# A change to a kernel

A Trainium2 kernel in Tile. Each change is traced through the code before it is run; then its result is given, and at the end why.

## The kernel

This version passes the check below. Parts that the changes do not touch are left out, as marked.

~~~python
from contextlib import ExitStack
import concourse.bass as bass
import concourse.tile as tile
from concourse import mybir
from concourse.masks import make_identity
from concourse._compat import with_exitstack
F32 = mybir.dt.float32
BF16 = mybir.dt.bfloat16
AF = mybir.ActivationFunctionType
ALU = mybir.AluOpType
AX = mybir.AxisListType
PSUM = bass.MemoryType.PSUM
P = 128
C = 64
HALF = 64
W = 128
ROWS = 4
N = ROWS * W
NCH = HALF // ROWS
DI = 128
DS = 16
DTR = 4
KC = 4
DEPTH = 2
HID = 170
REST_HID = HID - P
EPS = 1e-5
T = 1024
NT = 2 * NCH * N // T
PAD = KC - 1
G = 4
U = G * G
PW = W + 2
FEED, SCAN, MID, PROD, EXP, DECAY, REST = range(7)
IMAGE = 4 * NT * U
FRONT_STEP, MIX_STEP, FFN_STEP = 24, 13, 24
FRONT_AT, MIX_AT, FFN_AT = 593, 992, 1204
SILU, SOFTPLUS, GELU = 11, 18, 11
FIRST_FRONT_AT = -199
LAST_MIX_STEP, LAST_MIX_AT, LAST_FFN_STEP, LAST_FFN_AT = 16, 826, 8, 1084
PAIRS = (
    ((0, 0), (1, 0), (2, 0), (3, 0), (2, 1), (3, 1), (0, 1), (1, 1)),
    ((2, 0), (3, 0), (0, 0), (1, 0), (0, 1), (1, 1), (2, 1), (3, 1)),
)
@with_exitstack
def kernel_body(ctx: ExitStack, tc: tile.TileContext, a: dict, out: bass.AP):
    nc = tc.nc
    x = a["x"]
    B = x.shape[0]
    def logs_and_exps():
        nc.scalar.preload_act_table_set("natural_log_exp_and_others")
    def row(v):
        return v.rearrange("(c o) -> c o", o=1)
    wp = ctx.enter_context(tc.tile_pool(name="weights", bufs=1))
    def const(shape, name, dt=F32):
        return wp.tile(shape, dt, tag=name, name=name)
    dramp = ctx.enter_context(tc.tile_pool(name="spill", bufs=1, space=bass.MemoryType.DRAM))
    def dram(shape, name):
        return dramp.tile(shape, F32, tag=name, name=name + "_dram")
    def image(name):
        return dram([C, PW * PW + PW], name)
    def pixels(img):
        return img[:, 0 : PW * PW].rearrange("c (r w) -> c r w", w=PW)
    def clear(img, lo=0, hi=PW + 1):
        nc.sync.dma_start(
            img.rearrange("c (r w) -> c r w", w=PW)[:, lo:hi],
            zero.rearrange("c (o w) -> c o w", o=1).to_broadcast([C, hi - lo, PW]),
        )
    x_img, xm_img, xn_img = image("x"), image("xm"), image("xn")
    dw_img = [image(f"dw{i}") for i in range(2)]
    def copy_x(b, i):
        r = W // NCH
        nc.sync.dma_start(pixels(x_img)[:, 1 + r * i : 1 + r * i + r, 1 : W + 1], x[b, :, r * i : r * i + r, :])
    zero = const([C, PW], "zero")
# ... lines 75 to 118 left out
    wo = const([P, DEPTH, 2, 2, C], "wo")
    nc.gpsimd.memset(wo, 0.0)
    a_neg = const([P, DEPTH, 2, G, G], "a_neg")
    cbias = const([P, DEPTH, 2], "cbias")
# ... lines 123 to 133 left out
    FRONT_W, MIX_W, FFN_W = 6 * 32 + P, 12 * C, 18 * P + 2 * C + P + 2 * 9
    w_dram = [dram([P, n], f"w{i}") for i, n in enumerate((FRONT_W, MIX_W, FFN_W))]
    def front_weights(t):
        v = t[:, 0 : 6 * 32].rearrange("p (i r m) -> p i r m", i=2, m=32)
        return v[:, 0], v[:, 1], t[:, 6 * 32 : FRONT_W]
    def mix_weights(t):
        v = t[:, 0:MIX_W].rearrange("p (w i r m) -> p w i r m", w=2, i=2, m=C)
        return [(v[:, w, 0], v[:, w, 1]) for w in range(2)]
    def ffn_weights(t):
        v = t[:, 0 : 18 * P].rearrange("p (i r g m) -> p i r g m", i=2, r=3, m=P)
        o = 18 * P + 2 * C
        return v[:, 0], v[:, 1], t[:, o - 2 * C : o - C], t[:, o - C : o], t[0:C, o : o + P], t[:, o + P : FFN_W]
    with tc.tile_pool(name="wspill", bufs=1) as fp, tc.tile_pool(name="wprep", bufs=2) as pp, \
            tc.tile_pool(name="wps", bufs=4, space=PSUM) as pps:
        with tc.manual_schedule():
            wt = [fp.tile([P, n], F32, tag=f"w{i}", name=f"w{i}") for i, n in enumerate((FRONT_W, MIX_W, FFN_W))]
# ... lines 150 to 152 left out
            def twice(src, n, m, k=1):
                t = pp.tile([n, k, 2, m], F32, tag=f"twice{k * m}", name="twice")
                nc.vector.tensor_copy(t[:, :, 0, :], src.rearrange("n (m k) -> n k m", k=k))
                nc.scalar.copy(t[:, :, 1, :], src.rearrange("n (m k) -> n k m", k=k))
                return t.rearrange("n k h m -> n k (h m)")
            def turned(lhsT, rhs, m, n):
                t = pps.tile([P, N], F32, tag="wps", name="turned")
                nc.tensor.matmul(t[0:m, 0:n], lhsT, rhs, start=True, stop=True)
                return t
            def to_blocks(dst, t, k, n):
                half = dst.shape[1] // 2
                nc.vector.tensor_copy(dst[0:k, 0:n], t[0:k, 0:n])
                nc.scalar.copy(dst[k : 2 * k, half : half + n], t[k : 2 * k, 0:n])
            def by_taps(rows, taps, n, k):
                m = rows.shape[1]
                t = pp.tile([P, k, m], F32, tag=f"taps{k}", name="taps")
                nc.vector.tensor_tensor(
                    t[0:n], rows.rearrange("n (o m) -> n o m", o=1).to_broadcast([n, k, m]),
                    taps.rearrange("n (k o) -> n k o", o=1).to_broadcast([n, k, m]), ALU.mult,
                )
                return t[0:n]
            logs_and_exps()
            w1n = pp.tile([32, C * 9], F32, tag="w1n", name="w1n")
            nc.sync.dma_start(w1n, a["L0_conv_w1"].rearrange("o c i j -> o (c i j)"))
            resn = pp.tile([C, C * 9], F32, tag="resn", name="resn")
            nc.sync.dma_start(resn, a["L1_conv_resconv_w"].rearrange("o c i j -> o (c i j)"))
            dw2n = pp.tile([P, 9], F32, tag="dw2n", name="dw2n")
# ... lines 180 to 183 left out
            w2n = pp.tile([9, 32], F32, tag="w2n", name="w2n")
            nc.sync.dma_start(w2n, a["L0_conv_w2"].rearrange("o c i j -> o (c i j)"))
            dw1n = pp.tile([C, C], F32, tag="dw1n", name="dw1n")
            nc.sync.dma_start(dw1n, a["L1_conv_dw1_w"].rearrange("o c i j -> o (c i j)"))
            outn = pp.tile([C, HID], F32, tag="outn", name="outn")
# ... lines 189 to 192 left out
            for part in ((0, 0, 0, P), (1, 0, HID, P), (2, 0, HID + P, REST_HID), (2, C, P, REST_HID)):
                _, _, r0, n = part
                fn = pp.tile([P, C], F32, tag="fn", name="fn", bufs=4)
                nc.sync.dma_start(fn[0:n, :], fw[r0 : r0 + n, :])
                fdn = pp.tile([P, 9], F32, tag="fdn", name="fdn", bufs=4)
# ... lines 198 to 202 left out
            both = pp.tile([P, C], F32, tag="both", name="both", bufs=1)
# ... lines 204 to 248 left out
            sel_d = fp.tile([P, G, P], F32, tag="sel_d", name="sel_d")
            negmask = fp.tile([P, G], F32, tag="negmask", name="negmask")
# ... lines 251 to 259 left out
            for l in range(DEPTH):
                nw = pp.tile([P, 1], F32, tag="nw", name="nw")
                for h in range(2):
                    nc.sync.dma_start(nw[h * C : (h + 1) * C, :], row(a["L1_conv_m_norm_w"][l]))
                inx = pp.tile([DI, C], F32, tag="inx", name="inx")
                nc.sync.dma_start(inx, a["L1_conv_in_proj_w"][l, 0:DI, :])
                inz = pp.tile([DI, C], F32, tag="inz", name="inz")
# ... lines 267 to 270 left out
                on = pp.tile([C, DI], F32, tag="on", name="on")
# ... lines 272 to 277 left out
                for d in range(2):
                    cw = pp.tile([DI, KC], F32, tag="cw", name="cw")
# ... lines 280 to 286 left out
                    xdt = pp.tile([DTR, DI], F32, tag="xdt", name="xdt")
                    nc.sync.dma_start(xdt, a["L1_conv_xproj_w"][l, d, 0:DTR, :])
                    xbc = pp.tile([2 * DS, DI], F32, tag="xbc", name="xbc")
                    nc.sync.dma_start(xbc, a["L1_conv_xproj_w"][l, d, DTR : DTR + 2 * DS, :])
                    t = turned(xbc, ident[0:32, 0:32], DI, 32)
                    nc.scalar.copy(wbc[:, l, d, :], t[:, 0:32])
                    dtn = pp.tile([DI, DTR], F32, tag="dtn", name="dtn")
                    nc.sync.dma_start(dtn, a["L1_conv_dtproj_w"][l, d])
                    dtt = pp.tile([DTR, DI], F32, tag="dtt", name="dtt")
                    nc.scalar.copy(dtt, turned(dtn, ident, DTR, DI)[0:DTR, 0:DI])
                    nc.scalar.copy(wdt[:, l, d, :], turned(xdt, dtt, DI, DI)[:, 0:DI])
                    al = pp.tile([DI, DS], F32, tag="al", name="al")
                    nc.sync.dma_start(al, a["L1_conv_A_log"][l, d])
                    nc.scalar.activation(al, al, AF.Exp)
                    for g in range(G):
                        t = turned(sel_d[:, g, :], al, P, DS)
                        m = pp.tile([P, G, G], F32, tag="am", name="am")
# ... lines 304 to 312 left out
                    dp = pp.tile([DI, 1], F32, tag="dp", name="dp")
                    nc.sync.dma_start(dp, row(a["L1_conv_Dp"][l, d]))
                    nc.vector.tensor_scalar(dskip[:, l, d, :], ident, dp, None, ALU.mult)
    x1_dram = [dram([NCH, P, N], f"x1{i}") for i in range(2)]
    h0_dram = [dram([NT, P, N], f"h0{i}") for i in range(2)]
    h1_dram = dram([NT, P, N], "h1")
    hn0_dram = [dram([C, NT * T + 2 * PAD], f"hn0{i}") for i in range(2)]
    hn1_dram = dram([C, NT * T + 2 * PAD], "hn1")
    x2_dram = dram([NCH, P, N], "x2")
    yf_dram = dram([NT, DI, T], "yf")
    for t in (*hn0_dram, hn1_dram):
        nc.sync.dma_start(t[:, 0:PAD], zero[:, 0:PAD])
        nc.sync.dma_start(t[:, PAD + NT * T :], zero[:, 0:PAD])
    def first_row(c, h):
        return 2 * ROWS * c + ROWS * h
    steps = {}
    def at(time, phase, fn, *args):
        steps.setdefault((time, phase), []).append((fn, args))
    inp = ctx.enter_context(tc.tile_pool(name="in", bufs=2))
    wk = ctx.enter_context(tc.tile_pool(name="wk", bufs=2))
    sd = ctx.enter_context(tc.tile_pool(name="between", bufs=3, space=bass.MemoryType.DRAM))
    pw = ctx.enter_context(tc.tile_pool(name="ps_w", bufs=1, space=PSUM))
    py = ctx.enter_context(tc.tile_pool(name="ps_y", bufs=1, space=PSUM))
    pm = ctx.enter_context(tc.tile_pool(name="ps_mm", bufs=1, space=PSUM))
    pb = ctx.enter_context(tc.tile_pool(name="ps_bg", bufs=1, space=PSUM))
    pa = ctx.enter_context(tc.tile_pool(name="ps_acc", bufs=1, space=PSUM))
    turn = [0]
    def w_tile(name):
        turn[0] ^= 1
        return pw.tile([P, T], F32, tag=f"w{turn[0]}", name=name)
    def mm_tile(name):
        return pm.tile([P, N], F32, tag="mm", name=name)
    def bg_tile(name):
        return pb.tile([P, N], F32, tag="bg", name=name)
    def acc_tile(name):
        return pa.tile([P, N], F32, tag="acc", name=name)
    def stage(name):
        return wk.tile([P, T], F32, tag="stage", name=name, bufs=2)
    def tmp(name):
        return wk.tile([P, N], F32, tag="tmp", name=name, bufs=12)
    def window(img, name):
        return inp.tile([P, ROWS + 2, PW], F32, tag="win", name=name, bufs=4)
    def load_shifted(dst, img, c, h):
        for i in range(2):
            lo = PW * first_row(c, h) + i
            nc.sync.dma_start(
                dst[C * i : C * i + C].rearrange("p r w -> p (r w)"), img[:, lo : lo + (ROWS + 2) * PW]
            )
    def two_halves(outs, pair, last, wins, part, start=True, stop=True):
        for h, o in enumerate(outs):
            nc.tensor.matmul(
                o, pair[:, part, :], wins[h][:, part : part + ROWS, 0:W], start=start and part == 0, stop=False
            )
        for h, o in enumerate(outs):
            rows, lo = slice(C * h, C * h + C), 2 - h
            nc.tensor.matmul(
                o, last[rows, part, :], wins[h][rows, part : part + ROWS, lo : W + lo],
                start=False, stop=stop and part == 2,
            )
    def load_window(dst, img, c):
        for h in range(2):
            lo = PW * first_row(c, h)
            nc.sync.dma_start(
                dst[C * h : C * h + C].rearrange("p r w -> p (r w)"), img[:, lo : lo + (ROWS + 2) * PW]
            )
    def tap(win, k):
        i, j = divmod(k, 3)
        return win[:, i : i + ROWS, j : j + W]
    def as_rows(ap):
        return ap.rearrange("p (r w) -> p r w", w=W)
    class Norm:
        def means(self, ps, sq):
            self.mp = ps("ms")
            for w in range(ROWS):
                nc.tensor.matmul(
                    self.mp[:, 2 * w : 2 * w + 2], sq[:, W * w : W * w + W], half_mean, start=True, stop=True
                )
        def means_out(self):
            self.r = wk.tile([P, 2 * ROWS], F32, tag="r", name="r", bufs=4)
            nc.scalar.activation(self.r, self.mp[:, 0 : 2 * ROWS], AF.Ln, bias=eps)
            nc.scalar.activation(self.r, self.r, AF.Exp, scale=-0.5)
        def spread(self, ps):
            self.rb = ps("rb")
            for w in range(ROWS):
                for h in range(2):
                    nc.tensor.matmul(
                        self.rb[C * h : C * h + C, W * w : W * w + W],
                        self.r[:, 2 * w + h : 2 * w + h + 1].to_broadcast([P, C]), ident, start=True, stop=True,
                    )
    class Bg:
        weights = None
    def load_weights(i):
        Bg.weights = inp.tile([P, FFN_W], F32, tag="bgw", name="bgw", bufs=1)
        nc.sync.dma_start(Bg.weights[:, 0 : w_dram[i].shape[1]], w_dram[i])
    class Front:
        def __init__(self, b, c):
            self.b, self.c, self.p = b, c, b % 2
            self.n1, self.n2, self.n3 = Norm(), Norm(), Norm()
            self.t, self.wbk, self.alone = {}, {}, False
        def load_xa(self):
            self.xa = [window(x_img, "xa") for h in range(2)]
            for h in range(2):
                load_shifted(self.xa[h], x_img, self.c, h)
        def load_xb(self):
            self.xb = window(x_img, "xb")
            load_window(self.xb, x_img, self.c)
        def hidden(self, i):
            pair, last, _ = front_weights(Bg.weights)
            if i == 0:
                self.hp = acc_tile("hp")
            two_halves([self.hp[32 * h : 32 * h + 32, :] for h in range(2)], pair, last, self.xa, i)
        def hidden_out(self):
            self.ha = tmp("ha")
            nc.scalar.activation(hv[0:64, :], self.hp[0:64, :], AF.Identity, bias=b1)
            nc.scalar.activation(self.ha[0:64, :], self.hp[0:64, :], AF.Abs, bias=b1)
        def logits(self):
            self.lp = bg_tile("lp")
            for r in range(ROWS):
                o = self.lp[:, 18 * r : 18 * r + 18]
                nc.tensor.matmul(o, hv[:, W * r : W * r + W], w2v, start=True, stop=False)
                nc.tensor.matmul(o, self.ha[0:64, W * r : W * r + W], w2a, start=False, stop=True)
        def less_max(self):
            shape = [P, 2 * ROWS, 9]
            lp = self.lp[:, 0 : 18 * ROWS].rearrange("p (g k) -> p g k", k=9)
            mx = wk.tile([P, 2 * ROWS, 1], F32, tag="mx", name="mx", bufs=1)
            nc.vector.tensor_reduce(mx, lp, AX.X, ALU.max)
            self.lg = wk.tile(shape, F32, tag="lg", name="lg", bufs=1)
            nc.vector.tensor_tensor(self.lg, lp, mx.to_broadcast(shape), ALU.subtract)
        def exps(self):
            nc.scalar.activation(self.lg, self.lg, AF.Exp)
        def sums(self):
            self.sm = wk.tile([P, 2 * ROWS, 1], F32, tag="sm", name="sm", bufs=1)
            nc.vector.tensor_reduce(self.sm, self.lg, AX.X, ALU.add)
            nc.vector.reciprocal(self.sm, self.sm)
        def softmax(self):
            nc.gpsimd.tensor_tensor(self.lg, self.lg, self.sm.to_broadcast([P, 2 * ROWS, 9]), ALU.mult)
            self.sp = wk.tile([P, ROWS, 3, 18], BF16, tag="sp", name="sp", bufs=1)
        def piece(self, i):
            nc.scalar.copy(self.sp[:, :, i, :], self.lg.rearrange("p (r h) k -> p r (h k)", h=2))
        def less_piece(self, i):
            lg = self.lg.rearrange("p (r h) k -> p r (h k)", h=2)
            nc.gpsimd.tensor_tensor(lg, lg, self.sp[:, :, i, :], ALU.subtract)
        def turn(self):
            self.tp = pb.tile([54, ROWS, W], BF16, tag="bg", name="tp")
            for r in range(ROWS):
                nc.tensor.transpose(self.tp[:, r, :], self.sp[:, r, :, :].rearrange("p a k -> p (a k)"), identb)
        def turned(self):
            self.wt = wts[self.c % 2]
            nc.scalar.copy(self.wt[0:54, :], self.tp.rearrange("p r w -> p (r w)"))
        def weight(self, k):
            if not self.alone:
                self.wb = bg_tile("wb")
            else:
                if k % 2 == 0:
                    self.wbs = w_tile("wb")
                self.wb = self.wbs[:, N * (k % 2) : N * (k % 2) + N]
            self.wbk[k] = self.wb
            nc.tensor.matmul(self.wb, sel_k[:, k].rearrange("k h c -> k (h c)"), self.wt, start=True, stop=True)
        def weighted(self, k):
            self.t[k] = tmp("t")
            nc.vector.tensor_tensor(as_rows(self.t[k]), tap(self.xb, k), as_rows(self.wbk.pop(k)), ALU.mult)
        def gather(self, k):
            if self.alone and k == 0:
                self.x1 = self.t.pop(k)
            elif self.alone:
                nc.vector.tensor_tensor(self.x1, self.x1, self.t.pop(k), ALU.add)
            if self.alone:
                return
            if k == 0:
                self.acc = acc_tile("acc")
            nc.tensor.matmul(self.acc, ident, self.t.pop(k), start=(k == 0), stop=(k == 8))
        def filtered(self):
            if not self.alone:
                self.x1 = tmp("x1")
                nc.scalar.copy(self.x1, self.acc)
        def store_x1(self):
            nc.sync.dma_start(x1_dram[self.p][self.c], self.x1)
        def centered(self, ps, src):
            self.cp = ps("cp")
            nc.tensor.matmul(self.cp, center, getattr(self, src), start=True, stop=True)
        def centered_out(self):
            self.hc, self.sq = tmp("hc"), tmp("sq")
            nc.scalar.activation(self.sq, self.cp, AF.Square)
            nc.scalar.copy(self.hc, self.cp)
        def scaled(self, norm):
            nc.vector.tensor_tensor(self.hc, self.hc, norm.rb, ALU.mult)
        def first_norm(self):
            self.xn = self.hc
            nc.scalar.activation(self.xn, self.xn, AF.Identity, bias=vec["norm1_b"], scale=vec["norm1_w"])
        def pointwise(self):
            _, _, dw1 = front_weights(Bg.weights)
            self.dp = acc_tile("dwp")
            nc.tensor.matmul(self.dp, dw1, self.xn, start=True, stop=True)
        def pointwise_out(self):
            self.dwt = tmp("dwt")
            nc.scalar.activation(self.dwt, self.dp, AF.Identity, bias=vec["dw1_b"])
        def store_rows(self, img, t):
            for h in range(2):
                r0 = 1 + first_row(self.c, h)
                nc.sync.dma_start(
                    pixels(img)[:, r0 : r0 + ROWS, 1 : W + 1], as_rows(getattr(self, t)[C * h : C * h + C, :])
                )
        def second_norm(self):
            self.h0, self.sq = self.hc, tmp("sq")
            nc.scalar.activation(self.h0, self.h0, AF.Identity, bias=vec["pe_norm_b"], scale=vec["pe_norm_w"])
            nc.scalar.activation(self.sq, self.h0, AF.Square)
        def store_h(self):
            nc.sync.dma_start(h0_dram[self.p][self.c], self.h0)
        def third_norm(self):
            self.hn = tmp("hn")
            nc.vector.tensor_tensor(self.hn, self.h0, self.n3.rb, ALU.mult)
        def store_hn(self):
            for h in range(2):
                lo = PAD + N * (2 * self.c + h)
                nc.sync.dma_start(hn0_dram[self.p][:, lo : lo + N], self.hn[C * h : C * h + C, :])
        def plan(self, a):
            n1, n2, n3 = self.n1, self.n2, self.n3
            b = a - FRONT_STEP
            self.alone = a + FRONT_STEP < -2
            at(b - 5, REST, self.load_xa)
            for i in range(3):
                at(b + 1 + i, REST, self.hidden, i)
            at(b + 6, DECAY, self.hidden_out)
            at(b + 21, REST, self.logits)
            at(b + 23, DECAY, self.less_max)
            at(b + 23, DECAY, self.exps)
            at(b + 25, MID, self.sums)
            at(b + 25, REST, self.softmax)
            for i in range(3):
                at(b + 26 + 2 * i, DECAY, self.piece, i)
                if i < 2:
                    at(b + 27 + 2 * i, REST, self.less_piece, i)
            at(b + 31, REST, self.turn)
            at(b + 32, DECAY, self.turned)
            at(a + 6, REST, self.load_xb)
            for k in range(9):
                t = a + k + (k >= 3)
                at(t + 11, REST, self.weight, k)
                at(t + 12, MID, self.weighted, k)
                at(t + 13, REST, self.gather, k)
            at(a + 23, DECAY, self.filtered)
            at(a + 23, REST, self.store_x1)
            at(a + 23, REST, self.centered, acc_tile, "x1")
            at(a + 24, DECAY, self.centered_out)
            at(a + 25, REST, lambda: n1.means(bg_tile, self.sq))
            at(a + 26, DECAY, n1.means_out)
            at(a + 27, REST, n1.spread, bg_tile)
            at(a + 29, MID, self.scaled, n1)
            at(a + 29, DECAY, self.first_norm)
            at(a + 30, REST, self.pointwise)
            at(a + 31, DECAY, self.pointwise_out)
            at(a + 31, REST, self.store_rows, dw_img[self.p], "dwt")
            at(a + 31, REST, self.centered, acc_tile, "xn")
            at(a + 32, DECAY, self.centered_out)
            at(a + 33, REST, lambda: n2.means(acc_tile, self.sq))
            at(a + 34, DECAY, n2.means_out)
            at(a + 35, REST, n2.spread, acc_tile)
            at(a + 37, MID, self.scaled, n2)
            at(a + 37, DECAY, self.second_norm)
            at(a + 37, REST, self.store_h)
            at(a + 38, REST, lambda: n3.means(bg_tile, self.sq))
            at(a + 39, DECAY, n3.means_out)
            at(a + 47, REST, n3.spread, bg_tile)
            at(a + 49, MID, self.third_norm)
            at(a + 49, REST, self.store_hn)
    def plan_front(b, a):
        for i in range(NCH if b else 0):
            at(a - FRONT_STEP - 24 + i, REST, copy_x, b, i)
        at(a - FRONT_STEP - 3, REST, load_weights, 0)
        for c in range(NCH):
            Front(b, c).plan(a + FRONT_STEP * c)
    class Mix(Front):
        def load_conv(self, img, name, h):
            if h == 0:
                setattr(self, name, [])
            getattr(self, name).append(window(img, name))
            load_shifted(getattr(self, name)[h], img, self.c, h)
        def conv(self, which, win, i):
            pair, last = mix_weights(Bg.weights)[which]
            if i == 0:
                self.cv = acc_tile("cv")
            outs = [self.cv[C * h : C * h + C, :] for h in range(2)]
            two_halves(outs, pair, last, getattr(self, win), i, stop=(which == 0))
        def branch_out(self):
            self.dwv = tmp("dwv")
            nc.scalar.activation(self.dwv, self.cv, AF.Identity, bias=vec["dw2_b"])
        def load_h(self):
            self.h0 = tmp("h0")
            nc.sync.dma_start(self.h0, h0_dram[self.p][self.c])
        def add_h(self):
            nc.tensor.matmul(self.cv, ident, self.h0, start=False, stop=True)
        def load_x1(self):
            self.x1 = tmp("x1")
            nc.sync.dma_start(self.x1, x1_dram[self.p][self.c])
        def times(self):
            nc.vector.scalar_tensor_tensor(self.dwv, self.cv, vec["resconv_b"], self.dwv, ALU.add, ALU.mult)
        def plus(self):
            nc.gpsimd.tensor_tensor(self.x1, self.x1, self.dwv, ALU.add)
        def store_x2(self):
            nc.sync.dma_start(x2_dram[self.c], self.x1)
        def norm(self):
            nc.scalar.activation(self.hc, self.hc, AF.Identity, bias=vec["norm2_b"], scale=vec["norm2_w"])
        def plan(self, a):
            n1 = self.n1
            for h in range(2):
                at(a - 6 + h, REST, self.load_conv, dw_img[self.p], "dww", h)
                at(a - 4 + h, REST, self.load_conv, xm_img, "xmw", h)
            at(a - 1, REST, self.load_h)
            for i in range(3):
                at(a + i, REST, self.conv, 0, "dww", i)
                at(a + 3 + i, REST, self.conv, 1, "xmw", i)
            at(a + 3, DECAY, self.branch_out)
            at(a + 2, REST, self.load_x1)
            at(a + 5, REST, self.add_h)
            at(a + 8, MID, self.times)
            at(a + 8, REST, self.plus)
            at(a + 10, REST, self.store_x2)
            at(a + 10, REST, self.centered, bg_tile, "x1")
            at(a + 11, DECAY, self.centered_out)
            at(a + 12, REST, lambda: n1.means(bg_tile, self.sq))
            at(a + 13, DECAY, n1.means_out)
            at(a + 16, REST, n1.spread, bg_tile)
            at(a + 18, MID, self.scaled, n1)
            at(a + 18, DECAY, self.norm)
            at(a + 18, REST, self.store_rows, xn_img, "hc")
    def plan_mix(b, a, step):
        at(a - 4, REST, load_weights, 1)
        for c in range(NCH):
            Mix(b, c).plan(a + step * c)
    class Ffn:
        def __init__(self, b, c):
            self.b, self.c, self.alone = b, c, b == B - 1
            self.win, self.ga = {}, {}
        def load(self, h):
            if not self.alone:
                self.win[h] = window(xn_img, "fw")
            else:
                if h == 0:
                    self.fw = wk.tile([P, 2, T], F32, tag="bu", name="fw", bufs=4)
                self.win[h] = self.fw[:, h, 0 : (ROWS + 2) * PW].rearrange("p (r w) -> p r w", w=PW)
            load_shifted(self.win[h], xn_img, self.c, h)
        def conv(self, g, part):
            wpair, wlast, _, _, _, _ = ffn_weights(Bg.weights)
# ... lines 656 to 658 left out
            elif part == 0:
                self.p = [acc_tile("fp"), bg_tile("fp")]
            if g == 2:
                self.rest = self.p
# ... lines 663 to 670 left out
            for i in ((0,), (1,), (2,), ())[part]:
                for o, h, m in outs:
                    nc.tensor.matmul(
                        o, wpair[:, i, g, m], self.win[h][:, i : i + ROWS, 0:W], start=(i == 0), stop=False
                    )
            for i in ((), (), (0,), (1, 2))[part]:
                for o, h, m in outs:
                    rows, lo = slice(C * h, C * h + C), 2 - h
                    nc.tensor.matmul(
                        o, wlast[rows, i, g, m], self.win[h][rows, i : i + ROWS, lo : W + lo],
                        start=False, stop=(i == 2),
                    )
        def before_taps(self):
            _, _, _, _, win_b, _ = ffn_weights(Bg.weights)
            self.banks = [acc_tile("f1"), bg_tile("f1"), mm_tile("f1"), py.tile([P, N], F32, tag="y", name="f1")]
            for i, bank in enumerate(self.banks):
                lo = C * (i < 2)
                for h in range(2):
                    r0 = 3 * (i % 2)
                    nc.tensor.matmul(
                        bank[C * h : C * h + C, 0 : 3 * PW], win_b[:, lo : lo + C],
                        self.win[h][0:C, r0 : r0 + 3, :], start=True, stop=True,
                    )
        def before_taps_out(self):
            self.pre = wk.tile([P, 2, T], F32, tag="hs", name="f1", bufs=3)
            for i, bank in enumerate(self.banks):
                lo = 3 * PW * (i % 2)
                nc.scalar.copy(self.pre[:, i // 2, lo : lo + 3 * PW], bank[:, 0 : 3 * PW])
        def taps(self, i):
            _, _, _, _, _, wtap_b = ffn_weights(Bg.weights)
            win = self.pre[:, i, 0 : (ROWS + 2) * PW].rearrange("p (r w) -> p r w", w=PW)
            o = tmp("gt" if i == 0 else "ct")
            for k in range(9):
                w = wtap_b[:, 9 * (1 - i) + k : 9 * (1 - i) + k + 1]
                if k == 0:
                    nc.vector.tensor_scalar(as_rows(o), tap(win, k), w, None, ALU.mult)
                else:
                    nc.vector.scalar_tensor_tensor(as_rows(o), tap(win, k), w, as_rows(o), ALU.mult, ALU.add)
            if i == 0:
                self.gt = o
            else:
                self.rest = [None, o]
        def first_out(self, h):
            self.ga[h] = tmp("ga")
            nc.scalar.copy(self.ga[h], self.p[h])
        def gelus(self):
            if self.alone:
                nc.scalar.activation(self.gt, self.gt, AF.Gelu)
            else:
                self.gt = tmp("gt")
                nc.scalar.activation(self.gt, self.rest[0], AF.Gelu)
            for h in range(2):
                nc.scalar.activation(self.ga[h], self.ga[h], AF.Gelu)
            if not self.alone:
                logs_and_exps()
        def rest_times(self):
            nc.vector.tensor_tensor(self.gt, self.gt, self.rest[1], ALU.mult)
        def times(self, h):
            nc.vector.tensor_tensor(self.ga[h], self.ga[h], self.p[h], ALU.mult)
        def load_x2(self):
            self.o = tmp("o")
            nc.sync.dma_start(self.o, x2_dram[self.c])
        def project(self):
            _, _, wout_a, wout_b, _, _ = ffn_weights(Bg.weights)
            self.op = bg_tile("fo")
            o = [self.op[C * h : C * h + C, :] for h in range(2)]
            for h in range(2):
                nc.tensor.matmul(o[h], wout_a, self.ga[h], start=True, stop=False)
            for h in range(2):
                rows = slice(C * h, C * h + REST_HID)
                nc.tensor.matmul(o[h], wout_b[rows, :], self.gt[rows, :], start=False, stop=self.alone)
            if not self.alone:
                nc.tensor.matmul(self.op, ident, self.o, start=False, stop=True)
        def add(self):
            if self.alone:
                nc.vector.tensor_tensor(self.o, self.o, self.op, ALU.add)
            else:
                nc.scalar.copy(self.o, self.op)
        def store(self):
            for h in range(2):
                r0 = first_row(self.c, h)
                nc.sync.dma_start(
                    out[self.b, :, r0 : r0 + ROWS, :].rearrange("c r w -> c (r w)"), self.o[C * h : C * h + C, :]
                )
        def plan(self, a):
# ... lines 756 to 765 left out
            else:
                groups = ((0, 0, self.first_out, 5), (6, 2, None, 0), (14, 1, self.times, 20))
                gelus, out = GELU, 20
            for t, g, end, to in groups:
                for i in range(4):
                    at(a + t + (0 if self.alone else i), REST, self.conv, g, i)
                for h in range(2 if end else 0):
                    at(a + to, MID if end == self.times else DECAY, end, h)
            at(a + gelus, REST, self.gelus)
            at(a + gelus + 2, MID, self.rest_times)
            at(a + out - 5, REST, self.load_x2)
            at(a + out, REST, self.project)
            at(a + out + 2, DECAY, self.add)
            at(a + out + 2, REST, self.store)
    def plan_ffn(b, a, step):
        at(a - (10 if step == LAST_FFN_STEP else 4), REST, load_weights, 2)
        for c in range(NCH):
            Ffn(b, c).plan(a + step * c)
    gelu_times = {IMAGE * b + FFN_AT + FFN_STEP * c + GELU for b in range(B - 1) for c in range(NCH)}
    up, down = list(range(NT)), list(reversed(range(NT)))
    order = []
    for b in range(B):
        for l, d, ts, second in ((0, 0, up, False), (0, 1, down, True), (1, 1, down, False), (1, 0, up, True)):
            order += [(b, l, d, t, second) for t in ts]
    halves = [slice(0, N), slice(N, T)]
    class Chunk:
# ... lines 792 to 804 left out
        def load_hn(self):
            lo = T * self.t + (PAD if self.d else 0)
            hn = hn1_dram if self.l else hn0_dram[self.b % 2]
            self.hn2 = inp.tile([P, T + 2], F32, tag="hn2", name="hn2", bufs=1)
            for i in range(2):
                nc.sync.dma_start(
                    self.hn2[C * i : C * i + C, :], hn[:, lo + i : lo + i + T + 2]
                )
        def conv(self, h):
            if h == 0:
                self.xc = inp.tile([P, T], F32, tag="xc", name="xc", bufs=3)
            s = halves[h]
            self.xp = getattr(self, "xp", []) + [mm_tile("xp")]
            for i in range(2):
                nc.tensor.matmul(
                    self.xp[h], wx[:, self.l, self.d, i, :], self.hn2[:, s.start + 2 * i : s.stop + 2 * i],
                    start=(i == 0), stop=(i == 1),
                )
        def conv_out(self, h):
            nc.scalar.activation(
                self.xc[:, halves[h]], self.xp[h], AF.Identity, bias=cbias[:, self.l, self.d : self.d + 1]
            )
        def gate(self, h):
            rows, off = (slice(0, C), 0) if self.d else (slice(C, P), PAD - 1)
            self.zp = getattr(self, "zp", []) + [mm_tile("zp")]
            for i, s in enumerate(halves):
                nc.tensor.matmul(
                    self.zp[h][C * i : C * i + C, :], wz[rows, self.l, C * h : C * h + C],
                    self.hn2[rows, s.start + off : s.stop + off], start=True, stop=True,
                )
        def gate_out(self, h):
            if h == 0:
                self.gt = stage("gate")
            nc.scalar.copy(self.gt[:, halves[h]], self.zp[h])
        def silu(self):
            nc.scalar.activation(self.xc, self.xc, AF.Silu)
            if self.second:
                nc.scalar.activation(self.gt, self.gt, AF.Silu)
            logs_and_exps()
        def store_gate(self):
            self.gt_d = sd.tile([DI, T], F32, tag="gate", name="gate_dram", bufs=4)
            nc.sync.dma_start(self.gt_d, self.gt)
            self.gt = {}
        def load_gate(self, h):
            self.gt[h] = tmp("gate")
            nc.sync.dma_start(self.gt[h], self.gt_d[:, halves[h]])
        def step(self, h):
            self.dp = getattr(self, "dp", []) + [mm_tile("dp")]
            nc.tensor.matmul(
                self.dp[h], wdt[:, self.l, self.d, :], self.xc[:, halves[h]], start=True, stop=True
            )
        def step_out(self, h):
            if h == 0:
                self.dt = stage("dt")
            nc.scalar.activation(
                self.dt[:, halves[h]], self.dp[h], AF.Identity, bias=dtb[:, self.l, self.d : self.d + 1]
            )
        def softplus(self):
            dt = self.dt
            nc.scalar.activation(dt, dt, AF.Softplus)
            logs_and_exps()
        def bc(self):
            self.bcp = mm_tile("bcp")
            for i, s in enumerate(halves):
                nc.tensor.matmul(
                    self.bcp[32 * i : 32 * i + 32, :], wbc[:, self.l, self.d, :], self.xc[:, s],
                    start=True, stop=True,
                )
        def bc_out(self):
            self.bcs = tmp("bc")
            nc.scalar.copy(self.bcs[0:64, :], self.bcp[0:64, :])
        def store_bc(self):
            self.bc_d = sd.tile([2 * DS, T + 64], F32, tag="bc", name="bc_dram")
            for i, s in enumerate(halves):
                nc.sync.dma_start(self.bc_d[:, s], self.bcs[32 * i : 32 * i + 32, :])
        def store_dt(self):
            self.dt_d = sd.tile([DI, T], F32, tag="dt", name="dt_dram")
            nc.sync.dma_start(self.dt_d, self.dt)
        def dtx(self):
            self.du = stage("du")
            nc.gpsimd.tensor_tensor(self.du, self.dt, self.xc, ALU.mult)
        def store_du(self):
            self.du_d = sd.tile([DI, T], F32, tag="du", name="du_dram")
            nc.sync.dma_start(self.du_d, self.du)
        def load_channels(self, what, gp):
            src = {"dup": "du_d", "dtp": "dt_d"}[what]
            dst = inp.tile([P, 2, T], F32, tag=what, name=what, bufs=2)
            for n in range(G):
                nc.sync.dma_start(
                    dst.rearrange("(d n) g t -> n d g t", n=G)[n],
                    getattr(self, src)[64 * gp : 64 * gp + 64, :].rearrange("(g d) t -> d g t", g=2),
                )
            getattr(self, what)[gp] = dst
        def load_states(self, what, jp):
            lo = 2 * G * jp + (DS if what == "cp" else 0)
            dst = inp.tile([P, 2, T], F32, tag=f"{what}{jp}", name=what, bufs=1)
            for n in range(G):
                nc.sync.dma_start(
                    dst.rearrange("(d n) g t -> n d g t", n=G)[n],
                    self.bc_d[lo : lo + 2 * G, 0:T]
                    .rearrange("(o j n) t -> n o j t", o=1, j=2)[n].to_broadcast([32, 2, T]),
                )
            getattr(self, what)[jp] = dst
        def on_pool(self, u):
            if u % 2 or u % 8 == 4 or self.t0 + u - 1 in gelu_times:
                return False
            return True
        def over_pair(self, what, k):
            j = self.pairs[k][0]
            src = getattr(self, what)[j // 2][:, j % 2, :]
            return src.rearrange("p (o t) -> p o t", o=1).to_broadcast([P, 2, T])
        def drive(self, k):
            bu = wk.tile([P, 2, T], F32, tag="bu", name="bu", bufs=4)
            nc.gpsimd.tensor_tensor(bu, self.dup[self.pairs[k][1]], self.over_pair("bp", k), ALU.mult)
            self.bus[k] = bu
        def decay(self, u):
            k, i = divmod(u, 2)
            j, gp = self.pairs[k]
            g = 2 * gp + i
            w = w_tile("w")
            nc.scalar.activation(
                w, self.dtp[gp][:, i, :], AF.Exp, scale=a_neg[:, self.l, self.d, g, j : j + 1]
            )
            self.ws[u] = w
        def scan(self, u):
            k, i = divmod(u, 2)
            if u == 0:
                if self.first:
                    self.state = wk.tile([P, U], F32, tag="state", name="state")
                    nc.vector.memset(self.state, 0.0)
                else:
                    self.state = self.prev.state
            if i == 0:
                self.hss[k] = wk.tile([P, 2, T], F32, tag="hs", name="hs", bufs=3)
            w, hs, bu, s0 = self.ws.pop(u), self.hss[k][:, i, :], self.bus[k][:, i, :], self.column(u)
            to = hs if self.on_pool(u) else w
            if self.d == 0:
                nc.vector.tensor_tensor_scan(to, w, bu, s0, ALU.mult, ALU.add)
            else:
                nc.vector.tensor_tensor_scan(to[:, ::-1], w[:, ::-1], bu[:, ::-1], s0, ALU.mult, ALU.add)
            if self.on_pool(u):
                self.keep(u, to)
            else:
                self.ws[u] = w
        def column(self, u):
            (j, gp), i = self.pairs[u // 2], u % 2
            at = G * j + 2 * gp + i
            return self.state[:, at : at + 1]
        def keep(self, u, h):
            nc.scalar.copy(self.column(u), h[:, T - 1 : T] if self.d == 0 else h[:, 0:1])
        def product(self, u):
            k, i = divmod(u, 2)
            j, hs = self.pairs[k][0], self.hss[k][:, i, :]
            c = self.cp[j // 2][:, j % 2, :]
            if self.on_pool(u):
                nc.gpsimd.tensor_tensor(hs, hs, c, ALU.mult)
            else:
                w = self.ws.pop(u)
                nc.vector.tensor_tensor(hs, w, c, ALU.mult)
                self.keep(u, w)
        def collect(self, k):
            hs, gp = self.hss.pop(k), self.pairs[k][1]
            if k % 4 == 0:
                self.y = py.tile([P, N], F32, tag="y", name="y")
                for h, s in enumerate(halves):
                    nc.tensor.matmul(
                        self.y[C * h : C * h + C, :], dskip[:, self.l, self.d, C * gp : C * gp + C], self.xc[:, s],
                        start=True, stop=False,
                    )
            for h, s in enumerate(halves):
                for i in range(2):
                    lo = C * h + 32 * i
                    nc.tensor.matmul(
                        self.y[lo : lo + 32, :], sel_y, hs[:, i, s], start=False, stop=(k % 4 == 3)
                    )
        def load_yf(self, h):
            self.yf = tmp("yf")
            nc.sync.dma_start(self.yf, yf_dram[self.t][:, halves[h]])
        def add_yf(self):
            nc.tensor.matmul(self.y, ident, self.yf, start=False, stop=False)
        def y_out(self, h):
            self.yv[h] = tmp("yv")
            if self.second:
                nc.vector.tensor_tensor(self.yv[h], self.y, self.gt[h], ALU.mult)
            else:
                nc.scalar.copy(self.yv[h], self.y)
        def store_y(self, h):
            nc.sync.dma_start(yf_dram[self.t][:, halves[h]], self.yv[h])
        def load_h(self):
            self.h = wk.tile([P, N], F32, tag="h", name="h", bufs=2)
            nc.sync.dma_start(self.h, h1_dram[self.t] if self.l else h0_dram[self.b % 2][self.t])
        def project(self):
            self.op = mm_tile("op")
            for h in range(2):
                nc.tensor.matmul(
                    self.op, wo[:, self.l, h].rearrange("p i c -> p (i c)"), self.yv[h], start=(h == 0), stop=False
                )
            nc.tensor.matmul(self.op, ident, self.h, start=False, stop=True)
        def residual(self):
            nc.scalar.copy(self.h, self.op)
        def store_h(self):
            nc.sync.dma_start(h1_dram[self.t], self.h)
        def square(self):
            self.sq = tmp("sq")
            nc.scalar.activation(self.sq, self.op, AF.Square)
        def normed(self):
            self.hn = tmp("hn")
            nc.vector.tensor_tensor(self.hn, self.h, self.norm.rb, ALU.mult)
        def weighted(self):
            nc.scalar.activation(self.hn, self.hn, AF.Copy, scale=vec["normf_w"])
        def store_hn(self):
            for i in range(2):
                src = self.hn[C * i : C * i + C, :]
                if self.l == 0:
                    lo = PAD + T * self.t + N * i
                    nc.sync.dma_start(hn1_dram[:, lo : lo + N], src)
                else:
                    r0 = 1 + 2 * ROWS * self.t + ROWS * i
                    nc.sync.dma_start(pixels(xm_img)[:, r0 : r0 + ROWS, 1 : W + 1], as_rows(src))
        def plan(self):
            b = self.t0 - 2 * U
            def feed(t, fn, *args):
                if self.beside_front:
                    at(t, FEED, fn, *args)
                else:
                    at(t - 1, REST, fn, *args)
# ... lines 1031 to 1062 left out
            for u in range(U):
                at(b + u - 2, EXP, self.decay, u)
                at(b + u, SCAN, self.scan, u)
                at(b + u + self.on_pool(u), FEED if self.on_pool(u) else PROD, self.product, u)
            for h in range(2):
                if self.second:
# ... lines 1069 to 1071 left out
                if self.second:
                    at(b + 8 * h + 11, MID, self.y_out, h)
                else:
                    at(b + 8 * h + 11, DECAY, self.y_out, h)
                    at(b + 8 * h + 12, REST, self.store_y, h)
            if not self.second:
                return
            b += U
            n = self.norm
            at(b + 2, REST, self.load_h)
            feed(b + 5, self.project)
# ... lines 1083 to 1087 left out
            at(b + 13, DECAY, n.means_out)
            feed(b + 17, n.spread, mm_tile)
            at(b + 19, MID, self.normed)
            if self.l:
                at(b + 20, DECAY, self.weighted)
            at(b + 20, REST, self.store_hn)
    chunks = [Chunk(i) for i in range(len(order))]
    for i, c in enumerate(chunks):
        c.prev = chunks[i - 1] if i else None
        c.plan()
    rows = -(-(PW + 1) // NCH)
    for t, step, img in ((FIRST_FRONT_AT - 20, 2, dw_img[0]), (64, 8, xm_img), (192, 8, xn_img), (320, 8, dw_img[1])):
        for i in range(NCH):
            lo, hi = rows * i, min(rows * i + rows, PW + 1)
            if lo < hi:
                at(t + step * i, REST, clear, img, lo, hi)
    for b in range(B):
        a, last = IMAGE * b, b == B - 1
        plan_front(b, a - IMAGE + FRONT_AT if b else FIRST_FRONT_AT)
        plan_mix(b, a + (LAST_MIX_AT if last else MIX_AT), LAST_MIX_STEP if last else MIX_STEP)
        plan_ffn(b, a + (LAST_FFN_AT if last else FFN_AT), LAST_FFN_STEP if last else FFN_STEP)
    with tc.manual_schedule():
        for key in sorted(steps):
            for fn, args in steps[key]:
                fn(*args)
_INS = [
    "x", "L0_conv_w1", "L0_conv_b1", "L0_conv_w2", "L0_conv_b2", "L1_conv_norm1_w", "L1_conv_norm1_b",
    "L1_conv_norm2_w", "L1_conv_norm2_b", "L1_conv_pe_norm_w", "L1_conv_pe_norm_b", "L1_conv_m_norm_w",
    "L1_conv_in_proj_w", "L1_conv_conv_w", "L1_conv_conv_b", "L1_conv_xproj_w", "L1_conv_dtproj_w",
    "L1_conv_dtproj_b", "L1_conv_A_log", "L1_conv_Dp", "L1_conv_outproj_w", "L1_conv_normf_w",
    "L1_conv_resconv_w", "L1_conv_resconv_b", "L1_conv_dw1_w", "L1_conv_dw1_b", "L1_conv_dw2_w",
    "L1_conv_dw2_b", "L1_conv_ffn_in_w", "L1_conv_ffn_dw_w", "L1_conv_ffn_out_w",
]
def kernel(**inputs):
    import numpy as _np
    import concourse.bacc as _bacc
    import concourse.tile as _tile
    from concourse.bass_utils import run_bass_kernel_spmd as _run
    nc = _bacc.Bacc("TRN2", target_bir_lowering=False, num_devices=1, dynamic_dma_scratch_size=2048)
    arrays, args = {}, {}
    for name in _INS:
        v = _np.ascontiguousarray(inputs[name])
        arrays[f"in_{name}"] = v
        args[name] = nc.dram_tensor(f"in_{name}", v.shape, mybir.dt.from_np(v.dtype), kind="ExternalInput").ap()
    out = nc.dram_tensor("out_0", arrays["in_x"].shape, F32, kind="ExternalOutput").ap()
    with _tile.TileContext(nc) as tc:
        kernel_body(tc, args, out)
    r = _run(nc, [arrays], core_ids=[0])
    return r.results[0]["out_0"]
~~~

## The check

Each version is built for the chip and then run in the instruction-level simulator with its race detector on. The run must end, and the outputs must be finite and agree with the reference within bounds. A version can fail by a data race, a semaphore race, a deadlock, NaN or inf, wrong values, a read of memory that it has not written, or a refusal by the build. The simulator fills memory that was never written with NaN and refuses most reads of bytes that still belong to an earlier tile. Tile gives a tile its slot at its first write; tiles of one tag take their slots in the order in which the code first writes them, while other ready work may be reordered; a deadlock over slots is found when the kernel is built.

## Change 1, to the kernel above

~~~diff
--- before.py
+++ after.py
@@ -34,7 +34,7 @@
 FEED, SCAN, MID, PROD, EXP, DECAY, REST = range(7)
 IMAGE = 4 * NT * U
 FRONT_STEP, MIX_STEP, FFN_STEP = 24, 13, 24
-FRONT_AT, MIX_AT, FFN_AT = 593, 992, 1204
+FRONT_AT, MIX_AT, FFN_AT = 593, 992, 1202
 SILU, SOFTPLUS, GELU = 11, 18, 11
 FIRST_FRONT_AT = -199
 LAST_MIX_STEP, LAST_MIX_AT, LAST_FFN_STEP, LAST_FFN_AT = 16, 826, 8, 1084
@@ -349,7 +349,7 @@
     def stage(name):
         return wk.tile([P, T], F32, tag="stage", name=name, bufs=2)
     def tmp(name):
-        return wk.tile([P, N], F32, tag="tmp", name=name, bufs=12)
+        return wk.tile([P, N], F32, tag="tmp", name=name, bufs=11)
     def window(img, name):
         return inp.tile([P, ROWS + 2, PW], F32, tag="win", name=name, bufs=4)
     def load_shifted(dst, img, c, h):
@@ -532,7 +532,7 @@
             at(b - 5, REST, self.load_xa)
             for i in range(3):
                 at(b + 1 + i, REST, self.hidden, i)
-            at(b + 6, DECAY, self.hidden_out)
+            at(b + 5, DECAY, self.hidden_out)
             at(b + 21, REST, self.logits)
             at(b + 23, DECAY, self.less_max)
             at(b + 23, DECAY, self.exps)
@@ -547,7 +547,7 @@
             at(a + 6, REST, self.load_xb)
             for k in range(9):
                 t = a + k + (k >= 3)
-                at(t + 11, REST, self.weight, k)
+                at(t + 11, DECAY, self.weight, k)
                 at(t + 12, MID, self.weighted, k)
                 at(t + 13, REST, self.gather, k)
             at(a + 23, DECAY, self.filtered)
@@ -692,7 +692,7 @@
                         self.win[h][0:C, r0 : r0 + 3, :], start=True, stop=True,
                     )
         def before_taps_out(self):
-            self.pre = wk.tile([P, 2, T], F32, tag="hs", name="f1", bufs=3)
+            self.pre = wk.tile([P, 2, T], F32, tag="hs", name="f1", bufs=4)
             for i, bank in enumerate(self.banks):
                 lo = 3 * PW * (i % 2)
                 nc.scalar.copy(self.pre[:, i // 2, lo : lo + 3 * PW], bank[:, 0 : 3 * PW])
@@ -935,33 +935,32 @@
                 else:
                     self.state = self.prev.state
             if i == 0:
-                self.hss[k] = wk.tile([P, 2, T], F32, tag="hs", name="hs", bufs=3)
+                self.hss[k] = wk.tile([P, 2, T], F32, tag="hs", name="hs", bufs=4)
             w, hs, bu, s0 = self.ws.pop(u), self.hss[k][:, i, :], self.bus[k][:, i, :], self.column(u)
             to = hs if self.on_pool(u) else w
             if self.d == 0:
                 nc.vector.tensor_tensor_scan(to, w, bu, s0, ALU.mult, ALU.add)
             else:
                 nc.vector.tensor_tensor_scan(to[:, ::-1], w[:, ::-1], bu[:, ::-1], s0, ALU.mult, ALU.add)
-            if self.on_pool(u):
-                self.keep(u, to)
-            else:
+            if not self.on_pool(u):
                 self.ws[u] = w
         def column(self, u):
             (j, gp), i = self.pairs[u // 2], u % 2
             at = G * j + 2 * gp + i
             return self.state[:, at : at + 1]
-        def keep(self, u, h):
-            nc.scalar.copy(self.column(u), h[:, T - 1 : T] if self.d == 0 else h[:, 0:1])
+        def last(self, h):
+            return h[:, T - 1 : T] if self.d == 0 else h[:, 0:1]
         def product(self, u):
             k, i = divmod(u, 2)
             j, hs = self.pairs[k][0], self.hss[k][:, i, :]
             c = self.cp[j // 2][:, j % 2, :]
             if self.on_pool(u):
+                nc.gpsimd.tensor_copy(self.column(u), self.last(hs))
                 nc.gpsimd.tensor_tensor(hs, hs, c, ALU.mult)
             else:
                 w = self.ws.pop(u)
                 nc.vector.tensor_tensor(hs, w, c, ALU.mult)
-                self.keep(u, w)
+                nc.scalar.copy(self.column(u), self.last(w))
         def collect(self, k):
             hs, gp = self.hss.pop(k), self.pairs[k][1]
             if k % 4 == 0:
@@ -1123,7 +1122,7 @@
     import concourse.bacc as _bacc
     import concourse.tile as _tile
     from concourse.bass_utils import run_bass_kernel_spmd as _run
-    nc = _bacc.Bacc("TRN2", target_bir_lowering=False, num_devices=1, dynamic_dma_scratch_size=2048)
+    nc = _bacc.Bacc("TRN2", target_bir_lowering=False, num_devices=1, dynamic_dma_scratch_size=1024)
     arrays, args = {}, {}
     for name in _INS:
         v = _np.ascontiguousarray(inputs[name])
~~~

### Trace

1. Hunks in order.
- `FFN_AT` 1204 to 1202: the non-last `Ffn` plans and `gelu_times` move two steps earlier; touches `bgw`, `win`, `acc`, `bg`, `tmp`, `xn_img`, `on_pool`.
- `tmp` bufs 12 to 11, tiles of [128, 512] fp32.
- `hidden_out` from b+6 to b+5: reads `hp` (tag `acc`), writes `hv` and `ha` (tag `tmp`).
- `weight` from REST to DECAY at t+11: writes `wb` (tag `bg`, or `w0`/`w1` when alone).
- Tag `hs` bufs 3 to 4, in both places.
- `keep` removed; the state column is written in `product`, by GpSimd from `hs` or by ScalarE from `w`.
- `dynamic_dma_scratch_size` 2048 to 1024.

2. SBUF growth per partition. One `hs` slot is 2 × 1024 × 4 = 8192 B. One `tmp` slot is 2048 B and the scratch shrinks by 1024 B. Net growth is 8192 − 2048 − 1024 = 5120 B.

3. Printed SBUF total after the change, in bytes.
- `wk`: stage 8192, tmp 22528, bu 32768, hs 32768, h 4096, r 128, mx 32, lg 288, sm 32, sp 448, state 128; sum 101408.
- `inp`: win 4 × 3136 = 12544, bgw 2578 × 4 = 10312 (padded 10336), hn2 4128, xc 12288, dup 16384, dtp 16384, bp0, bp1, cp0, cp1 32768; sum 104832.
- Together 206240. The Trainium skill, page "SBUF — State Buffer", gives 224 KiB = 229376 B per partition, less the descriptor scratch: 228352. That leaves 22112 B for the `weights` pool.
- Weights from visible use: `wo` 2048; `wdt` and `dskip` 2048 each; `wx` 4096; `wz` 1024; `wbc` 512; `a_neg` 256; `zero` 544; `ident`, `center` 512 each; `identb` 256; `hv` 2048; two `wts` 2048 (bf16, [.., 512]); `sel_k` 9 × 128 × 2 = 2304; `sel_y` 128; small vectors some hundreds. About 20400 plus roughly 800, so near 21200 against 22112. The declarations are left out, so the total cannot be closed exactly; the estimate fits with under 1 KiB spare.

4. Does the smaller scratch starve a DMA? Every printed `dma_start` is on `nc.sync`, the hardware descriptor path; no printed DMA uses the GpSimd rings that the scratch holds.

5. State column, pool path. `scan` writes `to = hs` at (b+u, SCAN). `product` runs at (b+u+1, FEED). Does the copy see the raw scan result? `nc.gpsimd.tensor_copy(self.column(u), self.last(hs))` is written before `nc.gpsimd.tensor_tensor(hs, hs, c, ALU.mult)`, so it reads the column before the in-place product; Tile records that write-after-read on the `hs` tile. Both operands are SBUF fp32 on the same 128 partitions, which is legal for GpSimd, and each core stays on its own 16 partitions.

6. Is the column ready for its next reader? `on_pool` is true only for u in {0, 2, 6, 8, 10, 14}, so the write is emitted at most at b+15. The next chunk's scans start at b+16. The scan of the same u read `s0` one step earlier. Columns `G*j + 2*gp + i` are distinct across the 16 values of u: pair (0,0) gives 0 and 1, pair (2,1) gives 10 and 11, pair (1,1) gives 6 and 7. The `memset` at u == 0 precedes all of them.

7. Non-pool path: `w` lies in PSUM and is read by `nc.vector.tensor_tensor(hs, w, c, ...)`, then by `nc.scalar.copy(self.column(u), self.last(w))`. This is the body of the old `keep`; Tile serializes two engines on one bank of a tile, and GpSimd never receives `w`.

8. `gelu_times` is built from `FFN_AT` before chunks are planned, so `on_pool` answers alike in `plan`, `scan` and `product`. Times become 1213 + 24c: odd, 1213, 1237, up to 1573. With `t0` a multiple of 16 (its line is left out), `t0 + u − 1` odd means u even; 1214 mod 16 = 14 and 1238 mod 16 = 6. The old values gave 0 and 8. These u take the vector path, where `ws[u]` is put back by `scan` and popped by `product` in the same step.

9. `weight` one phase earlier. Within a step the order is MID, DECAY, REST, so `weighted(k−1)` at MID is still emitted before `weight(k)` allocates the single `bg` slot. Other `bg` users from 11 to 23, relative to a chunk's a, with the next chunk's first half at b = a: `weight` at 11, 12, 13, 15 to 20, last reader at 21 MID; `logits` at 21 REST, read 23; previous chunk's `n3.means` at 14 REST, read at (15, DECAY); `n3.spread` at 23 REST.
Suspicion: at key (a+15, DECAY), is `n3.means_out` emitted before `weight(3)`? Steps of one key run in insertion order, and chunk c−1 is planned before chunk c, so `means_out` reads `mp` first and frees the slot. `turned` at a+8 DECAY writes `wt` well before a+11.

10. Alone mode, a < −26 with a = −199 + 24c: `weight` takes `w_tile`. These steps end near −10; `decay` at EXP precedes DECAY in any shared step, and `wbs` is read at the following MID steps.

11. `hidden_out` at b+5. The last `hidden` matmul is at b+3 REST. `hv`'s previous reader `logits` is at b−3. Other DECAY work nearby: `first_norm` at b+5; `acc` users `n1` none, `pointwise` at b+6 REST. `hp` is freed a step sooner, which only loosens `acc`.

12. `FFN_AT` against `Mix`. The last mix chunk has a = 992 + 13 × 15 = 1187. Its last `mix_weights` use is at 1192; `load_weights(2)` is at 1198. `centered` on `bg` at 1197, read 1198; `means` 1199, read 1200; `spread` at 1203 REST, read at 1205 MID. `Ffn` chunk 0 group 0 starts at 1202 REST, on `acc_tile` and possibly `bg_tile`.
Suspicion: if group 0 writes `bg` "fp" at 1202 and holds it to `first_out` at 1207, `spread` at 1203 waits on the PE for that slot, ahead of `conv` parts at 1203 to 1205 that `first_out` needs. The old timing had part 0 at 1204, after `spread`. The branch above `elif part == 0` is left out and may treat group 0 differently: `Chunk`-style `mm` tiles are possible, and `project` writes `bg` at a+20, read at a+22, which leaves `bg` free at the next a+24. On the printed line, `self.p = [acc_tile("fp"), bg_tile("fp")]` is the path for part 0, and it forms a cycle: `spread` needs `bg`, held by "fp" until 1207; "fp" needs PE matmuls emitted after `spread` (Mix is planned first at key 1203).

13. `tmp` with 11 slots: live counts depend on the left-out parts of `Chunk.plan`; a shortage would also be a slot deadlock.

14. Weighing. The state rewrite is closed by the order of the two GpSimd lines. Space appears to fit narrowly. The `bg` cycle at steps 1202 to 1207 follows from the printed lines whenever B > 1 and would be found at build; the smaller `tmp` pool points the same way. Forecast: deadlock.

Verdict before the run: it deadlocks (chance of passing: 36 in 100).

### Result

The version deadlocked.

~~~text
DeadlockException: Deadlock detected!
Tile rb_26581 (needed by I-26582, InstMatmult from kernel.py::398) is waiting for a slot of tag 'bg' of pool 'ps_bg' (bufs=1); all of that tag's slots are held by fp_26562.
If the tiles on a line above must be live at the same time, raise bufs= for their tag or give some of them another tag.
  line 1132, in kernel: with _tile.TileContext(nc) as tc:
~~~

## Trying a fix

Step 12 found this: `rb_26581` is the last `Mix` chunk's `spread` at 1187 + 16 = 1203, and `fp_26562` took the one `bg` slot at 1202. `FFN_AT = 1202` caused it. 1204 puts group 0 after `spread`; the last image has 1082 before 1084 already.

~~~diff
--- before.py
+++ after.py
@@ -35,5 +35,5 @@
 IMAGE = 4 * NT * U
 FRONT_STEP, MIX_STEP, FFN_STEP = 24, 13, 24
-FRONT_AT, MIX_AT, FFN_AT = 593, 992, 1202
+FRONT_AT, MIX_AT, FFN_AT = 593, 992, 1204
 SILU, SOFTPLUS, GELU = 11, 18, 11
 FIRST_FRONT_AT = -199
~~~

At 1204 `fp` is first written after `rb` at 1203, and its wait ends with `scaled` at 1205 MID, which needs no later matmul of `fp`. Space totals stay as they were. The main risk is `tmp` with 11 slots, whose users are partly left out; a second deadlock could have been hidden. The `hs` change, the state copies and the earlier `weight` trace clean, so passing is more likely than not. Chance of passing: 77 in 100.

The patched version passed the check.

The pass confirms that `FFN_AT` alone set off the cycle, and that the 11 `tmp` slots, the four `hs` slots and the 1024 scratch build and run at this timing; the patched version was not run on a chip. The patch cures the fault and gives up one line of the change, the start of `Ffn` two steps earlier. The offset of `spread` in `Mix.plan` is another place to mend.

## Why change 1 failed

By the check's rule a tile takes its slot at its first write, and the slot stays taken until the tile's last access. A tile that holds the only slot of a tag may therefore not depend on instructions queued, on one engine, behind the first write of another tile of that tag. Before the change `spread` came one step ahead of `Ffn` group 0, and its reader `scaled` needed nothing from `fp`. With `FFN_AT` at 1202, `spread` stands on TensorE's queue between part 0 of `fp` and its parts 1 to 3, and `first_out`, which must read `fp` before the `bg` slot is free, waits for those parts.

On a chip. The build stops while the instructions are being ordered, so no program exists and nothing reaches a chip.

The trace in hindsight. Step 12 decided it, with the right pair and times. It left open whether group 0 takes the `elif part == 0` line, because the branch above is left out; the message settles this by naming an `fp` tile as holder of `bg`.

Step 3 rested on estimated weight sizes, step 8 on an unprinted `t0`, step 13 on left-out `Chunk.plan` lines. The patched version keeps `tmp` at 11, `hs` at 4 and the 1024 scratch, so the space fits, and the `tmp` shortage suspected in steps 13 and 14 does not occur with `FFN_AT` at 1204.

To carry over. When a stage's start time moves earlier in a hand-written schedule, list for each single-slot tag the first write and last read of the previous stage's final tiles against the new stage's first tiles. A tile that holds the slot and still needs instructions queued, on one engine, behind the waiting first write of another tile of that tag closes a cycle. A tag with more slots does the same once all of them are held in this way.
